# A change to a kernel

A Trainium2 kernel in raw Bass. Each change is traced through the code before it is run; then its result is given, and at the end why.

## The inputs

From the reference program:

~~~python
kernel_name = 'mk_decoder_postln_d1_seqx_r4_e5bc86'
~~~

The reference program's inputs, by name, type and shape:

~~~text
x: float32 [4, 512, 512]
ctx_1024: float32 [4, 512, 256]
L0_attn_wq: float32 [512, 2048]
L0_attn_wk: float32 [512, 2048]
L0_attn_wv: float32 [512, 2048]
L0_attn_conv_q_w: float32 [2048, 4]
L0_attn_conv_k_w: float32 [2048, 4]
L0_attn_conv_v_w: float32 [2048, 4]
L0_attn_A_log: float32 [16]
L0_attn_dt_bias: float32 [2048]
L0_attn_proxy_w: float32 [128, 128]
L0_attn_unc_w: float32 [512, 64]
L0_attn_head_embed: float32 [16, 4]
L0_attn_mlp_w1: float32 [8, 32]
L0_attn_mlp_b1: float32 [32]
L0_attn_mlp_w2: float32 [32, 32]
L0_attn_mlp_b2: float32 [32]
L0_attn_bb_w: float32 [32]
L0_attn_bb_b: float32 [1]
L0_attn_bd_w: float32 [32]
L0_attn_bd_b: float32 [1]
L0_attn_lam_w: float32 [32]
L0_attn_lam_b: float32 [1]
L0_attn_ab_w: float32 [32]
L0_attn_ab_b: float32 [1]
L0_attn_ad_w: float32 [32]
L0_attn_ad_b: float32 [1]
L0_attn_g1_w: float32 [512, 128]
L0_attn_g2_w: float32 [128, 2048]
L0_attn_g2_b: float32 [2048]
L0_attn_onorm_w: float32 [128]
L0_attn_wo: float32 [2048, 512]
L0_xattn_in_proj_w: float32 [512, 256]
L0_xattn_conv_w: float32 [512, 4]
L0_xattn_conv_b: float32 [512]
L0_xattn_x_proj_w: float32 [48, 512]
L0_xattn_dt_proj_w: float32 [512, 16]
L0_xattn_dt_proj_b: float32 [512]
L0_xattn_A_log: float32 [512, 16]
L0_xattn_D: float32 [512]
L0_ffn_Wg: float32 [1408, 512]
L0_ffn_Wu: float32 [1408, 512]
L0_ffn_Wd: float32 [512, 1408]
L0_ffn_Wr: float32 [8, 512]
L0_ffn_Ag: float32 [8, 16, 512]
L0_ffn_Bg: float32 [8, 1408, 16]
L0_ffn_Au: float32 [8, 16, 512]
L0_ffn_Bu: float32 [8, 1408, 16]
L0_ffn_Ad: float32 [8, 16, 1408]
L0_ffn_Bd: float32 [8, 512, 16]
~~~

## The kernel

This version passes the check below. Parts that the changes do not touch are left out, as marked.

~~~python
import math
from contextlib import ExitStack
import concourse.bass as bass
from concourse import mybir
F32 = mybir.dt.float32
I32 = mybir.dt.int32
ALU = mybir.AluOpType
ACT = mybir.ActivationFunctionType
AX_X = mybir.AxisListType.X
P = 128
B, T, D = 4, 512, 512
DC = D // P
TT = T // P
H = 16
BINS = 64
HID = 32
EPS = 1e-6
NORM_EPS = 1e-5
LEVELS = 7
DI, DS, DR, CTX = 512, 16, 16, 256
# ... lines 21 to 28 left out
P_K, P_V, P_Q = 0, 1, 2
SLOW, FAST = 0, 1
NEG_K, QUERY = 0, 1
PAIRS = 2 * TT
C_G2B, C_BIAS1, C_DECAY = 12, 13, 14
UNITS = H * B
FINE = 5
BW = 32
HB = BW // 2
# ... lines 38 to 41 left out
S_K, S_V, S_VH, S_ERR = range(4)
# ... lines 43 to 47 left out
def compact(ap, h):
    return ap.rearrange("p x (s h) -> p x s h", h=h)
def sums_of(level, rates=slice(0, 2)):
# ... lines 51 to 57 left out
    def has(self, ahead):
        return 0 <= self.n + ahead < UNITS
    def due(self, ahead, per, count):
        return per * (self.n + ahead) + count
    def head_due(self, ahead, per, count):
        return per * ((self.n + ahead) // B) + count
    def head(self, ahead):
        return (self.n + ahead) // B
    def batch(self, ahead):
        return (self.n + ahead) % B
    def ring(self, ahead, size):
        return (self.n + ahead) % size
def need(engine, semaphore, value):
    if value > 0:
        engine.wait_ge(semaphore, value)
# ... lines 73 to 75 left out
def attn_stage(nc, io):
    with ExitStack() as ctx:
        def sb(name, shape, dt=F32):
            return ctx.enter_context(nc.sbuf_tensor("a_" + name, shape, dt))
        spent = io.setdefault("spent", [])
        def sem(name):
            spent.append(ctx.enter_context(nc.semaphore("a_" + name)))
            return spent[-1]
        pb = ctx.enter_context(nc.psum_tensor("a_pb", [P, 8, 512], F32))
        sum_w = sb("sum_w", [P, P + SUMS])
# ... lines 86 to 97 stand in the diff
        w1_diag = sb("w1_diag", [TT * 4, P])
# ... lines 99 to 105 left out
        taps = sb("taps", [P, 3, 4])
# ... lines 107 to 109 left out
        acc = sb("acc", [P, 3, T])
# ... lines 111 to 114 left out
        junk = sb("junk", [P, 2, TT, P])
        gram = sb("gram", [P, TT, 2, BW])
        dots = sb("dots", [P, TT, 2])
        vvh = sb("vvh", [P, TT])
# ... lines 119 to 124 stand in the diff
        feats_t = sb("feats_t", [TT * 4, P])
# ... lines 126 to 138 left out
        nq = sb("nq", [P, 2, 2, 2, T])
        ks = sb("ks", [P, 2, 2, T])
        apt_fine = sb("apt_fine", [P, PAIRS, 2, BW])
        apt = sb("apt", [P, 2, PAIRS, P])
# ... lines 143 to 151 left out
        state = sb("state", [P, 2, P])
# ... lines 153 to 169 stand in the diff
        r_psum = pb[:, RU, 0:2 * P].rearrange("p (r t) -> p r t", r=2)
# ... lines 171 to 173 left out
        o_psum = r_psum[:, SLOW]
# ... lines 175 to 178 left out
        x_psum = pb[:, INV, PAIRS * HB:2 * PAIRS * HB].rearrange("p (i t) -> p i t", i=PAIRS)
# ... lines 180 to 192 left out
        def fine_psum(level):
            return pb[:, level % 2, 0:2 * PAIRS * HB].rearrange("p (i k t) -> p i k t", i=PAIRS, k=2)
        def lo_hi(pair):
            lo = slice(2 * BW * pair, 2 * BW * pair + BW)
            return lo, slice(lo.stop, lo.stop + BW)
        def block_of(g):
# ... lines 199 to 205 stand in the diff
            sem("v_turned"), sem("v_kept"), sem("vhat"), sem("v_squared"), sem("vh_squared"))
        err_ready, vvh_ready, err_squared = sem("err_ready"), sem("vvh_ready"), sem("err_squared")
        gram_sum, gram_kept, dots_ready = sem("gram_sum"), sem("gram_kept"), sem("dots_ready")
# ... lines 209 to 223 left out
        kt_sum, kt_ready, r_sum, r0_ready, r_ready = (
# ... lines 225 to 232 stand in the diff
        const_in, zeroed, soft, bias_sum, bias_kept = (
# ... lines 234 to 254 left out
        with nc.Block() as block:
            @block.sync
            def _(sp):
# ... lines 258 to 260 left out
                def slot(s):
# ... lines 262 to 295 left out
                        rows_of(R_QUERY, 48)
# ... lines 297 to 304 stand in the diff
                            sp.dma_start(g2[:], io["g2"][s.head(-3) + 1]).then_inc(g2_in, 16)
                    if s.has(3) and s.batch(3) == B - 1 and s.n + 3 < UNITS - 1:
                        for i, landed in ((P_K, wk_in), (P_V, wv_in)):
                            hold(projected, s.due(3, 3, i + 1))
                            sp.dma_start(w_qkv[:, i], io["w_qkv"][s.head(3) + 1][:, i]).then_inc(landed, 16)
                sp.dma_start(w_qkv[:, P_K], io["w_qkv"][0][:, P_K]).then_inc(wk_in, 16)
                sp.dma_start(x_t[:, :, 0:T], io["x_t"][:, :, 0:T]).then_inc(x_in[0], 16)
                sp.dma_start(head_cols[:, 0:H, 0:13], io["head_cols"]).then_inc(const_in, 16)
                sp.dma_start(w_qkv[:, P_V], io["w_qkv"][0][:, P_V]).then_inc(wv_in, 16)
                for dst, src in ((small[:], "small"), (sum_w[:], "sum_w"), (proxy[:], "proxy"), (eye[:], "eye"),
# ... lines 315 to 317 left out
                    sp.dma_start(dst, io[src]).then_inc(const_in, 16)
                sp.dma_start(w_qkv[:, P_Q], io["w_qkv"][0][:, P_Q]).then_inc(wq_in, 16)
# ... lines 320 to 322 left out
                over_units(slot)
# ... lines 324 to 330 stand in the diff
            @block.tensor
            def _(pe):
                def project(s, ahead, i, k):
                    b = s.batch(ahead)
# ... lines 335 to 440 left out
                def recur_odd(s, c):
                    m2, chunk = s.ring(-1, 2), slice(c * P, (c + 1) * P)
                    pe.wait_ge(u_ready, s.due(-1, TT, c + 1))
                    if c == 0:
                        pe.wait_ge(apt_spread, s.due(-1, 1, 1))
# ... lines 446 to 456 stand in the diff
                        pe.wait_ge(kt_ready, s.due(-1, TT - 1, c + 1))
                        need(pe, state_ready, s.due(-1, TT - 1, c))
                        for rate in (SLOW, FAST):
                            mm = nc.tensor.matmul(s_psum[:, rate], kt_sb[:, rate], u_sb[:, rate],
# ... lines 461 to 516 left out
                def gram_kq(s):
                    pe.wait_ge(silued, s.due(2, 3, P_Q + 1))
                    pe.wait_ge(vh_squared, s.due(2, 1, 1))
                    for t in range(TT):
                        for g in range(BLOCKS):
                            at = slice(t * P + g * BW, t * P + (g + 1) * BW)
                            mm = nc.tensor.matmul(gram_psum[block_of(g), t], kq[:, s.ring(2, 4), NEG_K, at],
# ... lines 524 to 535 stand in the diff
                    nc.tensor.matmul(rows_psum, vals[:].rearrange("p q c -> p (q c)"), sum_w[:],
                                     start=True, stop=True).then_inc(rows_sum, 1)
                def gate_logits(s):
                    pe.wait_ge(g2_in, s.head_due(-3, 16, 16))
                    if s.has(2):
                        pe.wait_ge(convolved, s.due(2, 3, P_Q + 1))
                    need(pe, gate_ready, s.due(-3, 1, 0))
                    b = s.batch(-3)
                    nc.tensor.matmul(pb[:, KQ_BANK], g2[:], g_t[:, b * T:(b + 1) * T],
# ... lines 545 to 552 stand in the diff
# ... lines 553 to 609 left out
                def slot(s):
# ... lines 611 to 629 left out
                    if late.has(0):
# ... lines 631 to 638 stand in the diff
                        project(late, 3, P_K, 0)
                    if s.n == UNITS + 1:
# ... lines 641 to 755 left out
            def _(act):
# ... lines 757 to 797 left out
                def scale_r0(s):
# ... lines 799 to 801 left out
                    for rate in (SLOW, FAST):
                        last = nc.scalar.activation(r_sb[:, rate], v_tok[:, s.ring(-1, 4), 0], ACT.Copy,
                                                    scale=beta_v[:, s.ring(-1, 4), rate, 0:1])
                    last.then_inc(r0_ready, 1)
                def copy_kt(s, c):
                    act.wait_ge(kt_sum, s.due(-1, TT - 1, c + 1))
                    need(act, s_sum, s.due(-1, TT - 1, c))
                    nc.scalar.copy(kt_sb[:], kt_psum).then_inc(kt_ready, 1)
                def hide_1(s):
                    if s.batch(1) == 0:
                        head_col(bias1, s, 1, C_BIAS1)
                    act.wait_ge(hid1_sum, s.due(1, 1, 1))
# ... lines 814 to 827 stand in the diff
                    nc.scalar.activation(hid2[:], hop, ACT.Silu, bias=small[:, 5:6]).then_inc(hid2_ready, 1)
                def tanh_t(s):
                    act.wait_ge(z_ready, s.due(1, 1, 1))
                    need(act, vals_ready, s.due(1, 1, 0))
                    nc.scalar.activation(t_out[:], z_out[:], ACT.Tanh, scale=0.5).then_inc(t_ready, 1)
# ... lines 833 to 878 left out
                def copy_ks(s):
                    need(act, kt_sum, s.due(-1, TT - 1, TT - 1))
                    act.wait_ge(silued, s.due(1, 3, P_K + 1))
                    odd = right(kq[:, s.ring(1, 4), NEG_K:NEG_K + 1], 1)
                    nc.scalar.copy(right(ks[:, s.ring(1, 2)], 1), spread(odd, [P, 2, T // 2, 1])).then_inc(ks_ready, 1)
                def log_err(s):
# ... lines 885 to 893 stand in the diff
                    lo, hi = lo_hi(0)
                    nc.scalar.copy(x_half[hi, :, lo], xy32_psum[hi])
# ... lines 896 to 908 left out
                def exp_e1(s):
                    act.wait_ge(rows_in, s.due(1, 48, 16))
                    need(act, nq_decayed, s.due(0, LEVELS, 1))
                    nc.scalar.activation(e1[:], rows[:, R_AMP:6], ACT.Exp, scale=decay[:]).then_inc(e1_ready, 1)
                def exp_tot(s):
                    if s.batch(1) == 0:
                        head_col(decay, s, 1, C_DECAY)
                    act.wait_ge(sums_in, s.due(1, 16, 16))
# ... lines 917 to 926 stand in the diff
                        last = nc.scalar.copy(y_inv[0:P // 2, s.ring(0, 2), pairs_of(rate), P // 2:P],
                                              y64_psum[half_of(rate)])
                    last.then_inc(y64_ready, 1)
                def copy_feats(s):
                    act.wait_ge(feats_sum, s.due(2, 1, 1))
                    need(act, hid1_sum, s.due(2, 1, 0))
                    nc.scalar.copy(feats_t[:], hop[0:TT * 4]).then_inc(feats_kept, 1)
                def ssm_first(step):
                    v_bank = pb[:, V_BANK]
                    if step < ET:
                        act.wait_ge(first_projected, step + 1)
                        nc.scalar.activation(first_tap[:, step], v_bank, ACT.Copy,
                                             scale=first_cols[:, step, 3:4]).then_inc(first_tapped, 1)
# ... lines 940 to 976 left out
                def slot(s):
# ... lines 978 to 1002 left out
                    if s.n == UNITS + 1:
# ... lines 1004 to 1009 stand in the diff
# ... lines 1010 to 1012 left out
                    if s.n == UNITS + 1:
# ... lines 1014 to 1021 stand in the diff
# ... lines 1022 to 1034 left out
                    if s.n == UNITS + 1:
                        ssm_first(FIRST_DT + 1)
# ... lines 1037 to 1043 stand in the diff
                        copy_32(late)
# ... lines 1045 to 1068 left out
                    if late.has(0):
# ... lines 1070 to 1077 stand in the diff
                        ssm_first(FIRST_EXP)
# ... lines 1079 to 1104 left out
                    if s.has(2):
                        tap(s, 2, P_Q)
                    if s.n == UNITS - 1:
# ... lines 1108 to 1119 stand in the diff
                nc.scalar.activation(cols[:, 10], cols[:, 10], ACT.Ln, bias=1.0).then_inc(soft, 1)
# ... lines 1121 to 1123 left out
            def _(dve):
# ... lines 1125 to 1141 stand in the diff
                    dve.wait_ge(silued, s.due(1, 3, P_K + 1))
                    need(dve, kt_sum, s.due(-1, TT - 1, TT - 1))
                    even = left(kq[:, s.ring(1, 4), NEG_K:NEG_K + 1], 1)
                    nc.vector.tensor_tensor(left(ks[:, s.ring(1, 2)], 1), spread(even, [P, 2, T // 2, 1]),
                                            right(e1[:], 1), ALU.mult).then_inc(ks_decayed, 1)
                def decay_nq(s, level):
                    hs, n2 = 1 << level, s.ring(0, 2)
# ... lines 1149 to 1175 left out
                def keep(s, level):
# ... lines 1177 to 1185 left out
                    nc.vector.copy_predicated(
                        right(apt_fine[:].rearrange("p i k t -> p (i k) t"), hs),
                        spread(compact(mask_u[:, level:level + 1], hs), [P, 2 * PAIRS, HB // hs, hs]),
                        compact(src.rearrange("p i k t -> p (i k) t"), hs)).then_inc(kept, 1)
                def grow(s, level):
                    hs = 1 << level
                    dve.wait_ge(x_sum, s.due(0, FINE - 1, level))
# ... lines 1193 to 1200 stand in the diff
                    dve.wait_ge(vals_ready, s.due(0, 1, 1))
                    need(dve, apt_spread, s.due(-1, 1, 1))
                    dve.sem_inc(passed, 1)
# ... lines 1204 to 1206 left out
                def seed_y(s):
                    dve.wait_ge(y_reset, s.due(0, 1, 1))
# ... lines 1209 to 1217 stand in the diff
                    dve.wait_ge(s_sum, s.due(-1, TT - 1, c + 1))
# ... lines 1219 to 1247 left out
                def dot_vvh(s):
# ... lines 1249 to 1251 left out
                    for t in range(TT):
                        last = nc.vector.tensor_tensor_reduce(
# ... lines 1254 to 1277 stand in the diff
                    nc.vector.reciprocal(invs[:], dens[:]).then_inc(invs_ready, 1)
                def prepare_nq(s, kind):
                    free, count, landed = ((r_sum, TT - 1, 32), (o_sum, TT, 48))[kind]
                    dve.wait_ge(silued, s.due(1, 3, P_Q + 1))
                    dve.wait_ge(rows_in, s.due(1, 48, landed))
                    need(dve, free, s.due(-1, count, count))
                    part = nq[:, s.ring(1, 2), kind]
# ... lines 1285 to 1324 left out
                def slot(s):
# ... lines 1326 to 1331 left out
                        keep(late, 1)
# ... lines 1333 to 1339 stand in the diff
                    if s.n == UNITS:
# ... lines 1341 to 1348 left out
                        residual(late, 1)
# ... lines 1350 to 1355 stand in the diff
                    if late.has(2):
# ... lines 1357 to 1372 left out
                        gate_o(late)
# ... lines 1374 to 1379 stand in the diff
                    if late.has(0):
                        keep(late, 4)
# ... lines 1382 to 1394 stand in the diff
                        ssm_first(2)
                    if late.has(1):
# ... lines 1397 to 1402 stand in the diff
                        first_ks(late)
                    if late.has(1):
                        prepare_nq(late, QUERY)
# ... lines 1406 to 1412 stand in the diff
                        ssm_first(3)
                    if s.n == UNITS - 1:
# ... lines 1415 to 1426 left out
                for i in range(3):
                    nc.vector.tensor_copy(taps[:, i], head_cols[:, 0, 4 * i:4 * i + 4]).then_inc(taps_ready, 1)
                for src, dst in ((small[:, 6:11], cols[:, 5, 0:5]), (small[:, 11:16], b_out[:])):
                    for o, base, delta, op in ((0, 0, 1, ALU.subtract), (1, 0, 1, ALU.add),
# ... lines 1431 to 1437 stand in the diff
                dve.wait_ge(zeroed, 1)
                nc.vector.tensor_scalar(head_cols[:, 0:H, C_G2B], head_cols[:, 0:H, C_G2B], 0.5, None, ALU.mult)
# ... lines 1440 to 1445 left out
            def _(pool):
# ... lines 1447 to 1473 left out
                def norms_dens(s):
# ... lines 1475 to 1487 left out
                    pool.sem_inc(passed, 1)
# ... lines 1489 to 1491 left out
                    nc.gpsimd.tensor_scalar(dens[:, 2], dens[:, 2], EPS, None, ALU.add).then_inc(dens_ready, 1)
                    b = s.batch(2)
                    pool.wait_ge(ent_ready, 1 if s.n == -2 else 2)
# ... lines 1495 to 1500 stand in the diff
                    need(pool, o_sum, s.due(-2, TT, TT))
                    pool.sem_inc(passed, 1)
# ... lines 1503 to 1531 left out
                def reset_y(s):
                    if s.has(0):
                        pool.drain()
                        pool.wait_ge(xy32_sum, s.due(0, 1, 1))
                        pool.sem_inc(passed, 1)
                    nc.gpsimd.tensor_copy(y_fine[:], spread(eye[:].unsqueeze(1), [P, PAIRS, BW])).then_inc(y_reset, 1)
                def slot(s):
                    late = s.at(-1)
                    if late.has(1):
# ... lines 1541 to 1546 stand in the diff
# ... lines 1547 to 1549 left out
                    if late.has(1):
# ... lines 1551 to 1558 stand in the diff
                over_units(slot)
def norm_deviation(act, stats, eps_col, var_ready, dev_ready, due):
    act.wait_ge(var_ready, due)
    act.activation(stats[:, :, 6:7], stats[:, :, 7:8], ACT.Sqrt, bias=eps_col[:]).then_inc(dev_ready, 1)
# ... lines 1563 to 1575 left out
        last = dve.tensor_scalar(out[:, i], sums[:, i], stats[:, i, 8:9], stats[:, i, 6:7],
                                 ALU.subtract, ALU.mult)
    return last
def ssm_block_stage(nc, io):
    with ExitStack() as ctx:
        def sb(name, shape):
            return ctx.enter_context(nc.sbuf_tensor("m_" + name, shape, F32))
        def ps(name, shape):
            return ctx.enter_context(nc.psum_tensor("m_" + name, list(shape), F32))
        def sem(name):
            return ctx.enter_context(nc.semaphore("m_" + name))
        ROWS, LEAD = 3, 4
# ... lines 1588 to 1593 stand in the diff
# ... lines 1594 to 1596 left out
        cols = sb("cols", [P, ET, 4 + 1 + 1 + 1 + DS])
# ... lines 1598 to 1614 left out
        w_o = io["big"][:, 0:H * D].rearrange("p (h d) -> p h d", h=H)
        o_t = io["big"][:, H * D:].rearrange("p (q h t) -> p q h t", q=2, h=H)
# ... lines 1617 to 1627 left out
        MEAN, VAR, DEV, SHIFT = 8, 9, 10, 11
# ... lines 1629 to 1634 stand in the diff
        neg_a_ready = sem("neg_a_ready")
        projected = sem("projected")
        tapped = sem("tapped")
        convolved = sem("convolved")
# ... lines 1639 to 1698 left out
        with nc.Block() as block:
# ... lines 1700 to 1705 stand in the diff
                sp.dma_start(ident[:], io["ident"]).then_inc(weights, 16)
# ... lines 1707 to 1763 left out
            def _(pe):
                pe.wait_ge(weights, 16 * 6)
                def prepare(b, step):
# ... lines 1767 to 1786 left out
                    else:
                        pe.wait_ge(dbl_ready, b)
                        pe.wait_ge(convolved, done + ET)
# ... lines 1790 to 1794 left out
                def project(b, tt, head):
# ... lines 1796 to 1802 stand in the diff
                    mm = nc.tensor.matmul(p_o[:], o_t[:, q % 2, head], w_o[:, head], start=(head == 0), stop=(head == H - 1),
                                          skip_group_check=True)
                    if head == H - 1:
# ... lines 1806 to 1884 left out
            def _(act):
# ... lines 1886 to 1963 left out
                def decay(j):
# ... lines 1965 to 1969 left out
                    if row >= 2 and et == 0:
# ... lines 1971 to 1982 stand in the diff
# ... lines 1983 to 2181 left out
def mlp_stage(nc, io):
    with ExitStack() as ctx:
        def sb(name, shape, dt=F32):
            return ctx.enter_context(nc.sbuf_tensor("f_" + name, shape, dt))
        def sem(name):
            return ctx.enter_context(nc.semaphore("f_" + name))
        pb = ctx.enter_context(nc.psum_tensor("f_pb", [P, 8, 512], F32))
        ident, w_r, before = io["ident_sb"], io["w_r_sb"], io["before_sb"]
        eps_col = sb("eps_col", [P, 1])
# ... lines 2191 to 2205 left out
        gate = sb("gate", [P, 3, T])
# ... lines 2207 to 2256 left out
        stored = sem("stored")
# ... lines 2258 to 2480 left out
def layouts(inputs, np):
    a = {k.replace("L0_", ""): np.asarray(v) for k, v in inputs.items()}
    def pack(x):
        return np.ascontiguousarray(x)
# ... lines 2485 to 2487 left out
        return pack(np.kron(np.eye(TT, dtype=np.float32), x))
    ident = np.eye(P, dtype=np.float32)
# ... lines 2490 to 2504 left out
    out["w1_embed"] = pack(np.tile(a["attn_mlp_w1"][4:8], (1, B)))
    out["embed_t"] = pack(a["attn_head_embed"].T)
    out["small"] = pack(np.concatenate([
        np.tile(a["attn_mlp_w1"][0:4].T, (B, 1)),
# ... lines 2509 to 2517 stand in the diff
    out["w_qkv"] = pack(np.concatenate([heads, np.zeros_like(heads[:1])]))
    out["g2"] = pack(a["attn_g2_w"].reshape(P, H, P).transpose(1, 0, 2))
# ... lines 2520 to 2526 left out
    for level in range(FINE):
# ... lines 2528 to 2546 left out
    out["before"] = pack(np.tile(np.tril(np.ones((E, E), np.float32), -1)[None], (P, 1, 1)))
# ... lines 2548 to 2554 left out
    io = {n: nc.dram_tensor("in_" + n, a.shape, mybir.dt.from_np(a.dtype), kind="ExternalInput").ap()
          for n, a in arrays.items()}
# ... lines 2557 to 2559 left out
        io[name] = nc.dram_tensor(name, shape, F32, kind="Internal").ap()
# ... lines 2561 to 2574 left out
~~~

## The check

Each version is built for the chip and then run in the instruction-level simulator with its race detector on. The run must end, and the outputs must be finite and agree with the reference within bounds. A version can fail by a data race, a semaphore race, a deadlock, NaN or inf, wrong values, a read of memory that it has not written, or a refusal by the build. The simulator fills memory that was never written with NaN and refuses most reads of bytes that still belong to an earlier tile.

## Change 1, to the kernel above

~~~diff
--- before.py
+++ after.py
@@ -86,12 +86,9 @@
         ident = sum_w[:, 0:P]
         eye = sb("eye", [P, BW])
         eye_i = sb("eye_i", [P, BW], I32)
-        mean_w = sb("mean_w", [P, P])
-        eps_col = sb("eps_col", [P, 1])
-        onorm_half = sb("onorm_half", [P, 1])
         mask_u = sb("mask_u", [P, FINE, HB], I32)
         mask_l = sb("mask_l", [P, FINE, HB], I32)
-        small = sb("small", [P, 49])
+        small = sb("small", [P, 48])
         x_t = io["shared"]
         g_t = sb("g_t", [P, B * T])
         head_cols = sb("head_cols", [P, H + 1, 15])
@@ -119,6 +116,7 @@
         squares = sb("squares", [P, 4, TT])
         norms = sb("norms", [P, 4, TT])
         halves = sb("halves", [P, 4, TT])
+        minus_halves = sb("minus_halves", [P, TT])
         dens = sb("dens", [P, 3, TT])
         invs = sb("invs", [P, 3, TT])
         feats = sb("feats", [P, TT, 4])
@@ -153,17 +151,17 @@
         r_sb = sb("r_sb", [P, 2, P])
         u_sb = sb("u_sb", [P, 2, P])
         kt_sb = sb("kt_sb", [P, 2, P])
-        o_t = sb("o_t", [P, 4, T])
-        o_sq = sb("o_sq", [P, T])
-        logs_o = sb("logs_o", [P, T])
-        rroot_rows = sb("rroot_rows", [P, T])
+        o_tok = sb("o_tok", [P, 4, TT, P])
+        o_even = sb("o_even", [P, TT, P])
+        o_out = sb("o_out", [P, 2, T])
+        o_squares = sb("o_squares", [P, 3, TT])
         lgs = nq[:].rearrange("p n k r t -> p (n k r t)")[:, 0:3 * B * TT * BINS].rearrange("p (q i n) -> p q i n", q=3, n=BINS)
-        g1 = o_sq[:].rearrange("p (k c) -> p k c", k=DC)
-        unc = logs_o[:, 0:DC * BINS].rearrange("p (k n) -> p k n", k=DC)
-        w1_embed = logs_o[0:4, DC * BINS:DC * BINS + P]
-        embed_t = logs_o[0:4, DC * BINS + P:DC * BINS + P + H]
-        cols = rroot_rows[:, 0:12 * B * TT].rearrange("p (q i) -> p q i", q=12)
-        chunk_rows = rroot_rows[:, 12 * B * TT:12 * B * TT + TT]
+        g1 = o_even[:]
+        unc = o_out[:, 0, 0:DC * BINS].rearrange("p (k n) -> p k n", k=DC)
+        w1_embed = o_out[0:4, 0, DC * BINS:DC * BINS + P]
+        embed_t = o_out[0:4, 0, DC * BINS + P:DC * BINS + P + H]
+        cols = o_out[:, 1, 0:12 * B * TT].rearrange("p (q i) -> p q i", q=12)
+        chunk_rows = o_out[:, 1, 12 * B * TT:12 * B * TT + TT]
         gate = sb("gate", [P, T])
         KQ_BANK, V_BANK, INV, RU, KT_S, HOP = 2, 3, 4, 5, 6, 7
         v_psum = pb[:, V_BANK].rearrange("p (c t) -> p c t", c=TT)
@@ -199,7 +197,7 @@
             return slice(g * BW, (g + 1) * BW)
         wk_in, wv_in, wq_in, g2_in = sem("wk_in"), sem("wv_in"), sem("wq_in"), sem("g2_in")
         rows_out, rows_in, sums_in = sem("rows_out"), sem("rows_in"), sem("sums_in")
-        o_stored = (sem("o_stored0"), sem("o_stored1"), sem("o_stored2"), sem("o_stored3"))
+        o_stored = (sem("o_stored0"), sem("o_stored1"))
         projected = sem("projected")
         taps_ready, tapped, convolved, silued = sem("taps_ready"), sem("tapped"), sem("convolved"), sem("silued")
         v_turned, v_kept, vhat, v_squared, vh_squared = (
@@ -225,8 +223,9 @@
             sem("kt_sum"), sem("kt_ready"), sem("r_sum"), sem("r0_ready"), sem("r_ready"))
         u_sum, u_ready, o_sum, o_kept, s_sum, state_ready = (
             sem("u_sum"), sem("u_ready"), sem("o_sum"), sem("o_kept"), sem("s_sum"), sem("state_ready"))
-        o_squared, mean_sum, mean_logged, rroot_ready = (
-            sem("o_squared"), sem("mean_sum"), sem("mean_logged"), sem("rroot_ready"))
+        o_squared, rroot_ready, o_scaled, o_turned = (
+            sem("o_squared"), sem("rroot_ready"), sem("o_scaled"), sem("o_turned"))
+        tap_added, grown = sem("tap_added"), sem("grown")
         gate_sum, gate_ready, o_ready = sem("gate_sum"), sem("gate_ready"), sem("o_ready")
         cleared, passed = sem("cleared"), sem("passed")
         x_in = [sem(f"x_in{b}") for b in range(B)]
@@ -297,8 +296,8 @@
                     if s.has(-3):
                         hold(o_ready, s.due(-3, 1, 1))
                         b = s.batch(-3)
-                        sp.dma_start(io["attn_o"][s.head(-3)][:, b * T:(b + 1) * T], o_t[:, s.ring(-3, 4)]
-                                     ).then_inc(o_stored[s.ring(-3, 4)], 16)
+                        sp.dma_start(io["attn_o"][s.head(-3)][:, b * T:(b + 1) * T], o_out[:, s.ring(-3, 2)]
+                                     ).then_inc(o_stored[s.ring(-3, 2)], 16)
                         if b == B - 1 and s.n - 3 < UNITS - 1:
                             hold(gate_sum, s.due(-3, 1, 1))
                             hold(g2_in, s.head_due(-3, 16, 16))
@@ -324,7 +323,7 @@
                 sp.wait_ge(first_dbl_ready, 1)
                 sp.dma_start(io["ssm_bc"][0], first_dbl[DR:]).then_inc(first_dbl_stored, 16)
                 for stored in o_stored:
-                    sp.wait_ge(stored, 16 * UNITS // 4)
+                    sp.wait_ge(stored, 16 * UNITS // 2)
                 for landed in (wk_in, wv_in, wq_in):
                     sp.wait_ge(landed, 16 * H)
                 sp.wait_ge(first_dbl_stored, 16)
@@ -446,11 +445,11 @@
                         pe.wait_ge(kept_32, s.due(-1, 1, 1))
                         pe.wait_ge(kept_64, s.due(-1, 1, 1))
                     for rate in (SLOW, FAST):
-                        mm = nc.tensor.matmul(o_psum, u_sb[:, rate], apt[:, m2, rate * TT + c],
+                        mm = nc.tensor.matmul(o_psum, apt[:, m2, rate * TT + c], u_sb[:, rate],
                                               start=(rate == SLOW), stop=(rate == FAST and c == 0))
                     if c:
                         for rate in (SLOW, FAST):
-                            mm = nc.tensor.matmul(o_psum, state[:, rate], nq[:, m2, QUERY, rate, chunk],
+                            mm = nc.tensor.matmul(o_psum, nq[:, m2, QUERY, rate, chunk], state[:, rate],
                                                   start=False, stop=(rate == FAST))
                     mm.then_inc(o_sum, 1)
                     if c < TT - 1:
@@ -524,12 +523,14 @@
                                                   kq[:, s.ring(2, 4), :, at], start=True, stop=True,
                                                   tile_position=(0, g * BW))
                     mm.then_inc(gram_sum, 1)
-                def mean_square(s):
-                    pe.wait_ge(o_squared, s.due(-2, 1, 1))
+                def turn_o(s):
+                    pe.wait_ge(o_scaled, s.due(-3, 1, 1))
                     if s.has(1):
                         pe.wait_ge(z_ready, s.due(1, 1, 1))
                         pe.wait_ge(rows_kept, s.due(1, 1, 1))
-                    nc.tensor.matmul(pb[:, HOP], mean_w[:], o_sq[:], start=True, stop=True).then_inc(mean_sum, 1)
+                    for t in range(TT):
+                        mm = nc.tensor.transpose(pb[:, HOP, t * P:(t + 1) * P], o_even[:, t], ident)
+                    mm.then_inc(o_turned, 1)
                 def turn_rows(s):
                     pe.wait_ge(vals_ready, s.due(1, 1, 1))
                     need(pe, dots_ready, s.due(1, 1, 1))
@@ -545,8 +546,8 @@
                                      start=True, stop=True).then_inc(gate_sum, 1)
                 def turn_feats(s):
                     pe.wait_ge(feats_ready, s.due(2, 1, 1))
-                    if s.has(-2):
-                        pe.wait_ge(mean_logged, s.due(-2, 1, 1))
+                    if s.has(-3):
+                        pe.wait_ge(o_ready, s.due(-3, 1, 1))
                     nc.tensor.matmul(hop[0:TT * 4], feats[:].rearrange("p c f -> p (c f)"), ident,
                                      start=True, stop=True).then_inc(feats_sum, 1)
                 def hidden_1(s):
@@ -631,8 +632,8 @@
                         w_fine_sum(late, 2)
                     if late.has(-1):
                         recur_odd(late, 1)
-                    if late.has(-2):
-                        mean_square(late)
+                    if late.has(-3):
+                        turn_o(late)
                     if late.has(0):
                         products(late, 4)
                     if late.has(3):
@@ -814,14 +815,23 @@
                     need(act, hid2_sum, s.due(1, 1, 0))
                     nc.scalar.activation(hid1[:], hop, ACT.Silu, bias=bias1[:]).then_inc(hid1_ready, 1)
                 def square_o(s):
+                    act.drain()
                     act.wait_ge(o_kept, s.due(-2, TT, TT))
-                    need(act, mean_sum, s.due(-2, 1, 0))
-                    nc.scalar.activation(o_sq[:], o_t[:, s.ring(-2, 4)], ACT.Square).then_inc(o_squared, 1)
+                    need(act, rroot_ready, s.due(-2, 1, 0))
+                    for t in range(TT):
+                        last = nc.scalar.activation(junk[:, 0, t], o_tok[:, s.ring(-2, 4), t], ACT.Square,
+                                                    accum_out=o_squares[:, 0, t:t + 1])
+                    last.then_inc(o_squared, 1)
+                def scale_o(s):
+                    act.wait_ge(rroot_ready, s.due(-3, 1, 1))
+                    need(act, o_turned, s.due(-3, 1, 0))
+                    for t in range(TT):
+                        last = nc.scalar.activation(o_even[:, t], o_tok[:, s.ring(-3, 4), t], ACT.Copy,
+                                                    scale=o_squares[:, 2, t:t + 1])
+                    last.then_inc(o_scaled, 1)
                 def copy_o(s, c):
                     act.wait_ge(o_sum, s.due(-1, TT, c + 1))
-                    if c == 0 and s.has(-5):
-                        act.wait_ge(o_stored[s.ring(-1, 4)], stored_due(s))
-                    nc.scalar.copy(o_t[:, s.ring(-1, 4), c * P:(c + 1) * P], o_psum).then_inc(o_kept, 1)
+                    nc.scalar.copy(o_tok[:, s.ring(-1, 4), c], o_psum).then_inc(o_kept, 1)
                 def hide_2(s):
                     act.wait_ge(hid2_sum, s.due(1, 1, 1))
                     need(act, out_sum, s.due(1, 1, 0))
@@ -885,9 +895,6 @@
                     act.wait_ge(normed, s.due(2, 1, 1))
                     need(act, feats_sum, s.due(2, 1, 0))
                     nc.scalar.activation(feats[:, :, 3], norms[:, S_ERR], ACT.Ln, bias=1.0).then_inc(l1p_ready, 1)
-                def log_mean(s):
-                    act.wait_ge(mean_sum, s.due(-2, 1, 1))
-                    nc.scalar.activation(logs_o[:], pb[:, HOP], ACT.Ln, bias=eps_col[:]).then_inc(mean_logged, 1)
                 def copy_xy32(s):
                     act.wait_ge(xy32_sum, s.due(0, 1, 1))
                     need(act, w_sum, s.due(-1, 6, 6))
@@ -917,10 +924,6 @@
                     need(act, state_ready, s.due(-1, TT - 1, TT - 1))
                     nc.scalar.activation(tot[:, s.ring(1, 2)], amp_sums[:], ACT.Exp,
                                          scale=decay[:]).then_inc(tot_ready, 1)
-                def root_rows(s):
-                    act.drain()
-                    need(act, o_ready, s.due(-2, 1, 0))
-                    nc.scalar.activation(rroot_rows[:], logs_o[:], ACT.Exp, scale=-0.5).then_inc(rroot_ready, 1)
                 def copy_y64(s):
                     act.wait_ge(y64_sum, s.due(0, 1, 1))
                     for rate in (SLOW, FAST):
@@ -1004,6 +1007,8 @@
                         ssm_first(FIRST_DBL)
                     if late.has(1):
                         tanh_t(late)
+                    if late.has(-3):
+                        scale_o(late)
                     if late.has(-1):
                         copy_kt(late, 1)
                     if late.has(2):
@@ -1014,8 +1019,6 @@
                         ssm_first(FIRST_DT)
                     if late.has(-1):
                         copy_u(late, 1)
-                    if late.has(-2):
-                        square_o(late)
                     if late.has(1):
                         copy_rows(late)
                     if late.has(-1):
@@ -1037,7 +1040,7 @@
                     if late.has(-1):
                         copy_u(late, 2)
                     if late.has(-2):
-                        log_mean(late)
+                        square_o(late)
                     if late.has(-1):
                         copy_o(late, 2)
                     if late.has(0):
@@ -1070,8 +1073,6 @@
                         copy_64(late)
                     if s.has(-1):
                         scale_r0(s)
-                    if late.has(-2):
-                        root_rows(late)
                     if s.n == UNITS + 2:
                         ssm_first(FIRST_LN)
                     if s.n == UNITS + 1:
@@ -1108,12 +1109,10 @@
                         ssm_first(1)
                     if s.has(1):
                         hide_1(s)
-                def stored_due(s):
-                    return 16 * ((s.n - 5) // 4 + 1)
                 act.wait_ge(const_in, 16 * CONSTANTS)
-                nc.scalar.activation(cols[:, 8], small[:, 17:33], ACT.Exp)
-                nc.scalar.activation(cols[:, 9], small[:, 33:49], ACT.Relu)
-                nc.scalar.activation(cols[:, 10], small[:, 33:49], ACT.Abs)
+                nc.scalar.activation(cols[:, 8], small[:, 16:32], ACT.Exp)
+                nc.scalar.activation(cols[:, 9], small[:, 32:48], ACT.Relu)
+                nc.scalar.activation(cols[:, 10], small[:, 32:48], ACT.Abs)
                 act.drain()
                 nc.scalar.activation(cols[:, 10], cols[:, 10], ACT.Exp, scale=-1.0)
                 act.drain()
@@ -1125,17 +1124,17 @@
                 def load_taps(s, ahead, i):
                     nc.vector.tensor_copy(taps[:, i].unsqueeze(1), head_cols[:, bass.ds(s.head(ahead) + 1, 1), 4 * i:4 * i + 4]
                                           ).then_inc(taps_ready, 1)
-                def convolve(s, ahead, i):
-                    dve.wait_ge(tapped, s.due(ahead, 3, i + 1))
+                def convolve(s, ahead, i, d):
+                    if d == 1:
+                        dve.wait_ge(tapped, s.due(ahead, 3, i + 1))
+                    else:
+                        dve.wait_ge(tap_added, s.due(ahead, 6, 2 * i + d - 1))
                     src = pb[:, V_BANK if i == P_V else KQ_BANK]
-                    for d in range(1, 4):
-                        last = nc.vector.scalar_tensor_tensor(acc[:, i, d:T], src[:, 0:T - d], taps[:, i, 3 - d:4 - d],
-                                                              acc[:, i, d:T], ALU.mult, ALU.add)
-                        if d < 3:
-                            dve.drain()
-                    last.then_inc(convolved, 1)
-                    if s.batch(ahead) == B - 1:
-                        dve.drain()
+                    last = nc.vector.scalar_tensor_tensor(acc[:, i, d:T], src[:, 0:T - d], taps[:, i, 3 - d:4 - d],
+                                                          acc[:, i, d:T], ALU.mult, ALU.add)
+                    last.then_inc(convolved if d == 3 else tap_added, 1)
+                    if d == 3 and s.batch(ahead) == B - 1:
+                        dve.wait_ge(convolved, s.due(ahead, 3, i + 1))
                         load_taps(s, ahead, i)
                 def first_ks(s):
                     dve.wait_ge(e1_ready, s.due(1, 1, 1))
@@ -1193,8 +1192,9 @@
                     dve.sem_inc(passed, 1)
                     nc.vector.copy_predicated(
                         left(x_fine[:], hs), spread(compact(mask_l[:, level:level + 1], hs), [P, PAIRS, HB // hs, hs]),
-                        compact(x_psum, hs))
-                    dve.drain()
+                        compact(x_psum, hs)).then_inc(grown, 1)
+                def turn_x(s, level):
+                    dve.wait_ge(grown, s.due(0, FINE, level + 1))
                     nc.vector.transpose(y_fine[:].rearrange("p i t -> p (i t)"),
                                         x_fine[:].rearrange("p i t -> p (i t)")).then_inc(xy_ready, 1)
                 def set_diag(s):
@@ -1209,9 +1209,9 @@
                     dve.sem_inc(passed, 1)
                     nc.vector.copy_predicated(
                         right(y_fine[:], 1), spread(compact(mask_u[:, 0:1], 1), [P, PAIRS, HB, 1]),
-                        compact(fine_psum(0)[:, :, NEG_K], 1))
+                        compact(fine_psum(0)[:, :, NEG_K], 1)).then_inc(grown, 1)
                 def turn_x0(s):
-                    dve.drain()
+                    dve.wait_ge(grown, s.due(0, FINE, 1))
                     nc.vector.transpose(x_fine[:].rearrange("p i t -> p (i t)"),
                                         y_fine[:].rearrange("p i t -> p (i t)")).then_inc(xy_ready, 1)
                 def new_state(s, c):
@@ -1254,24 +1254,26 @@
                             junk[:, 1, t], v_tok[:, s.ring(2, 4), t], v_psum[:, t], 1.0, 0.0, ALU.mult, ALU.add,
                             vvh[:, t:t + 1])
                     last.then_inc(vvh_ready, 1)
-                def gram_dots(s):
+                def gram_pick(s):
                     dve.wait_ge(gram_sum, s.due(2, 1, 1))
+                    need(dve, dots_ready, s.due(2, 1, 0))
                     nc.vector.tensor_tensor(
                         gram[:].rearrange("p c k t -> p (c k) t"), gram_psum.rearrange("p c k t -> p (c k) t"),
                         spread(eye[:].unsqueeze(1), [P, 2 * TT, BW]), ALU.mult).then_inc(gram_kept, 1)
-                    dve.drain()
+                def gram_dots(s):
+                    dve.wait_ge(gram_kept, s.due(2, 1, 1))
                     need(dve, normed, s.due(2, 1, 0))
                     need(dve, vals_ready, s.due(2, 1, 0))
                     nc.vector.tensor_reduce(dots[:].rearrange("p c k -> p (c k)"),
                                             gram[:].rearrange("p c k t -> p (c k) t"), AX_X, ALU.add
                                             ).then_inc(dots_ready, 1)
                 def gate_o(s):
-                    dve.wait_ge(rroot_ready, s.due(-3, 1, 1))
-                    o = o_t[:, s.ring(-3, 4)]
-                    nc.vector.scalar_tensor_tensor(o, o, onorm_half[:], rroot_rows[:], ALU.mult, ALU.mult)
-                    dve.drain()
+                    dve.wait_ge(o_turned, s.due(-3, 1, 1))
                     dve.wait_ge(gate_ready, s.due(-3, 1, 1))
-                    nc.vector.scalar_tensor_tensor(o, gate[:], 1.0, o, ALU.add, ALU.mult).then_inc(o_ready, 1)
+                    if s.has(-5):
+                        dve.wait_ge(o_stored[s.ring(-3, 2)], 16 * ((s.n - 3) // 2))
+                    nc.vector.scalar_tensor_tensor(o_out[:, s.ring(-3, 2)], gate[:], 1.0, pb[:, HOP],
+                                                   ALU.add, ALU.mult).then_inc(o_ready, 1)
                 def invert(s):
                     dve.wait_ge(dens_ready, s.due(2, 1, 1))
                     need(dve, vals_ready, s.due(2, 1, 0))
@@ -1333,7 +1335,11 @@
                     if late.has(0):
                         decay_nq(late, 1)
                     if late.has(2):
-                        convolve(late, 2, P_Q)
+                        convolve(late, 2, P_Q, 1)
+                    if late.has(2):
+                        convolve(late, 2, P_Q, 2)
+                    if late.has(2):
+                        convolve(late, 2, P_Q, 3)
                     if s.n == -1:
                         lower(1)
                         sum_widths(1)
@@ -1350,6 +1356,8 @@
                     if late.has(0):
                         grow(late, 1)
                     if late.has(0):
+                        turn_x(late, 1)
+                    if late.has(0):
                         keep(late, 2)
                     if late.has(0):
                         decay_nq(late, 3)
@@ -1374,6 +1382,8 @@
                     if late.has(0):
                         grow(late, 2)
                     if late.has(0):
+                        turn_x(late, 2)
+                    if late.has(0):
                         decay_nq(late, 5)
                     if late.has(-1):
                         new_state(late, 2)
@@ -1382,13 +1392,21 @@
                     if late.has(-1):
                         residual(late, 3)
                     if late.has(2):
+                        gram_pick(late)
+                    if late.has(2):
                         gram_dots(late)
                     if late.has(0):
                         grow(late, 3)
+                    if late.has(0):
+                        turn_x(late, 3)
                     if s.has(0):
                         set_diag(s)
                     if late.has(3):
-                        convolve(late, 3, P_K)
+                        convolve(late, 3, P_K, 1)
+                    if late.has(3):
+                        convolve(late, 3, P_K, 2)
+                    if late.has(3):
+                        convolve(late, 3, P_K, 3)
                     if s.n == -1:
                         lower(2)
                     if s.n == UNITS:
@@ -1397,6 +1415,8 @@
                         prepare_nq(late, NEG_K)
                     if late.has(0):
                         grow(late, 4)
+                    if late.has(0):
+                        turn_x(late, 4)
                     if late.has(0):
                         decay_nq(late, 6)
                     if late.has(1):
@@ -1406,7 +1426,11 @@
                     if late.has(2):
                         invert(late)
                     if s.has(2):
-                        convolve(s, 2, P_V)
+                        convolve(s, 2, P_V, 1)
+                    if s.has(2):
+                        convolve(s, 2, P_V, 2)
+                    if s.has(2):
+                        convolve(s, 2, P_V, 3)
                     if s.n == -1:
                         sum_widths(2)
                     if s.n == UNITS:
@@ -1431,7 +1455,6 @@
                                                (3, 3, 4, ALU.subtract), (4, 3, 4, ALU.add)):
                         nc.vector.tensor_tensor(dst[:, o:o + 1], src[:, base:base + 1], src[:, delta:delta + 1], op)
                     nc.vector.tensor_copy(dst[:, 2:3], src[:, 2:3])
-                nc.vector.tensor_scalar(onorm_half[:], small[:, 16:17], 0.5, None, ALU.mult)
                 dve.drain()
                 nc.vector.tensor_tensor(wo_diag[:], spread(cols[:, 5, 0:5].unsqueeze(2), [P, 5, TT]),
                                         spread(chunk_rows.unsqueeze(1), [P, 5, TT]), ALU.mult)
@@ -1495,6 +1518,15 @@
                     need(pool, feats_sum, s.due(2, 1, 0))
                     pool.sem_inc(passed, 1)
                     nc.gpsimd.tensor_copy(feats[:, :, 0], ent[:, b * TT:(b + 1) * TT])
+                def root_o(s):
+                    pool.drain()
+                    pool.wait_ge(o_squared, s.due(-2, 1, 1))
+                    need(pool, o_scaled, s.due(-2, 1, 0))
+                    pool.sem_inc(passed, 1)
+                    nc.gpsimd.tensor_scalar(o_squares[:, 1], o_squares[:, 0], 1.0 / P, NORM_EPS, ALU.mult, ALU.add)
+                    pool.drain()
+                    nc.gpsimd.tensor_tensor(o_squares[:, 2], o_squares[:, 1], minus_halves[:], ALU.pow)
+                    pool.drain().then_inc(rroot_ready, 1)
                 def spread_apt(s):
                     pool.wait_ge(kept, s.due(0, FINE, FINE))
                     pool.wait_ge(diag_set, s.due(0, 1, 1))
@@ -1541,6 +1573,8 @@
                         gates_vals(late)
                     if late.has(0):
                         spread_apt(late)
+                    if late.has(-2):
+                        root_o(late)
                     if late.has(2):
                         norms_dens(late)
                     if late.has(0):
@@ -1551,8 +1585,7 @@
                         reset_y(late)
                 nc.gpsimd.memset(head_cols[:, H], 0.0)
                 nc.gpsimd.memset(head_cols[:, 0:H, 13:15], 0.0)
-                nc.gpsimd.memset(mean_w[:], 1.0 / P)
-                nc.gpsimd.memset(eps_col[:], NORM_EPS)
+                nc.gpsimd.memset(minus_halves[:], -0.5)
                 pool.drain().then_inc(zeroed, 1)
                 pool.wait_ge(const_in, 16 * CONSTANTS)
                 pool.wait_ge(cleared, 1)
@@ -1588,6 +1621,7 @@
         N = ET * DS
         ident, w_r, before = io["ident_sb"], io["w_r_sb"], io["before_sb"]
         eps_col = sb("eps_col", [P, 1])
+        onorm = sb("onorm", [P, 2])
         ctx_t = io["soon"][:, 0:4 * T].rearrange("p (q k t) -> p q k t", q=2, k=2)
         w_in = io["soon"][:, 4 * T:].rearrange("p (k d) -> p k d", k=2)
         x2_t_0 = io["soon"][:, 0:4 * T].rearrange("p (k t) -> p k t", k=DC)
@@ -1629,6 +1663,9 @@
         weights = sem("weights")
         cols_in = sem("cols_in")
         o_weights = sem("o_weights")
+        w_o_ready = sem("w_o_ready")
+        onorm_in = sem("onorm_in")
+        half_ready = sem("half_ready")
         ctx_in = [sem(f"ctx_in{i}") for i in range(2)]
         o_in = [sem(f"o_in{i}") for i in range(2)]
         x_in = sem("x_in")
@@ -1700,6 +1737,7 @@
             @block.sync
             def _(sp):
                 sp.dma_start(cols[:], io["ssm_cols"]).then_inc(cols_in, 16)
+                sp.dma_start(onorm[:, 0:1], io["onorm"]).then_inc(onorm_in, 16)
                 for q in range(ROWS):
                     sp.dma_start(b_rows[:, q], spread(io["ssm_bc"][0, q:q + 1], [P, T])).then_inc(b_in[q], 16)
                     sp.dma_start(c_rows[:, q], spread(io["ssm_bc"][0, DS + q:DS + q + 1], [P, T])).then_inc(c_in[q], 16)
@@ -1796,7 +1834,7 @@
                     q = b * TT + tt
                     if head == 0:
                         if q == 0:
-                            pe.wait_ge(o_weights, 16)
+                            pe.wait_ge(w_o_ready, 4)
                         pe.wait_ge(o_in[q % 2], 16 * (q // 2 + 1))
                         if q:
                             pe.wait_ge(o_added, q)
@@ -1971,12 +2009,22 @@
                         act.wait_ge(scanned, row - 1)
                     nc.scalar.activation(da[:, row % 2, et, 1:T], delta[:, b % 2, et, 1:T], ACT.Exp,
                                          scale=neg_a[:, et, n:n + 1]).then_inc(da_ready, 1)
+                def scale_w_o(part):
+                    if part == 0:
+                        act.wait_ge(onorm_in, 16)
+                        nc.scalar.activation(onorm[:, 1:2], onorm[:, 0:1], ACT.Copy, scale=0.5).then_inc(half_ready, 1)
+                        act.wait_ge(half_ready, 1)
+                        act.wait_ge(o_weights, 16)
+                    heads = slice(part * H // 4, (part + 1) * H // 4)
+                    nc.scalar.activation(w_o[:, heads], w_o[:, heads], ACT.Copy, scale=onorm[:, 1:2]).then_inc(w_o_ready, 1)
                 for j in range(LEAD):
                     decay(j)
                 for b in range(B):
                     for i in range(N):
                         if b * N + i + LEAD < B * N:
                             decay(b * N + i + LEAD)
+                        if b == 0 and 4 <= i < 12 and i % 2 == 0:
+                            scale_w_o((i - 4) // 2)
                         step = ahead(b, i, ACT_STEPS)
                         if step is not None:
                             prepare(b + 1, step)
@@ -2509,9 +2557,9 @@
         np.tile(np.stack([a["attn_mlp_b1"], a["attn_mlp_b2"]], 1), (B, 1)),
         np.tile(np.stack([a["attn_" + n + "_w"] for n in ("bb", "bd", "lam", "ab", "ad")], 1), (B, 1)),
         np.tile(np.stack([a["attn_" + n + "_b"] for n in ("bb", "bd", "lam", "ab", "ad")], 1), (P, 1)),
-        a["attn_onorm_w"][:, None],
         np.tile(a["attn_A_log"][None, :], (P, 1)),
         a["attn_dt_bias"].reshape(H, P).T], axis=1))
+    out["onorm"] = pack(a["attn_onorm_w"][:, None])
     taps = [a["attn_conv_" + n + "_w"].reshape(H, P, 4) for n in "kvq"]
     out["head_cols"] = pack(np.concatenate(taps + [a["attn_g2_b"].reshape(H, P, 1)], axis=2).transpose(1, 0, 2))
     heads = np.stack([a["attn_w" + n].reshape(DC, P, H, P).transpose(2, 1, 0, 3) for n in "kvq"], axis=2)
~~~

### Trace

1. The hunks in order.
- Buffers: `mean_w`, `eps_col`, `onorm_half` go. `small` becomes 48 wide. `minus_halves` is new. `o_t`, `o_sq`, `logs_o`, `rroot_rows` become `o_tok`, `o_even`, `o_out`, `o_squares`, with the startup aliases moved.
- Semaphores: `o_stored` has two entries. `mean_sum` and `mean_logged` go. `o_scaled`, `o_turned`, `tap_added`, `grown` come.
- SP: stores from `o_out` ring 2; final wait `16 * UNITS // 2`.
- PE: output operands swapped; `turn_o` replaces `mean_square` in HOP; `turn_feats` waits on `o_ready`.
- ACT: `square_o` moved, `scale_o` new, `log_mean` and `root_rows` gone, `small` columns shifted.
- DVE: `convolve`, `grow`, `gram_dots` split; `gate_o` is one instruction reading HOP.
- Pool: `root_o`, a memset of `minus_halves`.
- SSM stage: `onorm`, `scale_w_o`, three semaphores. Layouts: `onorm` leaves `small`.

2. Aliases. `cols` takes 12·4·4 = 192 floats of `o_out[:, 1]`, and `chunk_rows` floats 192 to 195. `unc` takes 0 to 255 of `o_out[:, 0]`, `w1_embed` 256 to 383, `embed_t` 384 to 399. All lie inside 512. `g1` is `o_even[:]`, [P,4,128], the former shape. First overwrites come no earlier than unit 0 of `scale_o` and `gate_o`. Bytes per partition: removed 8192+3·2048+512+8+4; added 8192+2048+4096+48+16. The attention total shrinks; the SSM stage gains 8 bytes.

3. `small`: the removed column was 16, so A_log moves from 17:33 to 16:32 and dt_bias from 33:49 to 32:48. The reads follow, and columns 5 to 15 stay put.

4. Output math. A matmul gives `lhsT.T @ rhs` (the Trainium skill, "TensorE: Matmul & The Clock Gate"). `apt` as stationary and `u_sb` as moving give [token, value]; `nq[..., chunk]` with `state` gives the same layout. The start flags are unchanged. `copy_o` stores chunk c in `o_tok[:, ring, c]`, so a token's norm is a free-axis sum, as `accum_out` computes.

5. `o_tok` reuse. Unit u is copied at late = u+1, squared at u+2, scaled at u+3. Unit u+4 is copied at late = u+5. PE waited for `o_scaled` in `turn_o` of unit u before the `o_sum` of unit u+4. The reuse is ordered.

6. Norm chain. `square_o` waits for `o_kept` and for u earlier `rroot_ready`, so the old sums are free. `root_o` waits for `o_squared` u+1 and `o_scaled` u, so column 2 is free. It forms mean + NORM_EPS and raises it to -0.5, drains between, and signals on a drain. `scale_o` waits for `rroot_ready` u+1 and `o_turned` u. Is `junk[:, 0]` shared with another engine? DVE's printed use is `junk[:, 1]`; the remaining users are left out. The `act.drain()` orders earlier ACT writes.

7. Could `root_o` close a cycle? Pool runs `gates_vals`, `spread_apt`, `root_o`, `norms_dens`. `root_o` needs `square_o`, which stands after `copy_u(late, 2)` on ACT. A cycle would need ACT to wait, directly or through another engine, on Pool work queued behind `root_o`, such as `norms_dens`, as in `log_err` through `normed`, before `square_o`. The call of `log_err` is left out. `norms_dens` already stood behind `spread_apt`, which needs `keep(late, 4)`, after `gate_o` on DVE; a late position on ACT fits this, but it is not shown.

8. HOP. `turn_o` writes four 128-column transposes, the full bank, after `z_ready` and `rows_kept`. `gate_o` waits for `o_turned` and reads it as its only PSUM tensor. `turn_feats` waits for `o_ready` u+1. Does that wait deadlock? `feats_ready` depends on Pool work after `spread_apt`, hence on DVE past `gate_o`. `gate_o`'s own waits need PE only up to `turn_o`, preceded by `recur_odd(late, 1)` and `w_fine_sum(late, 2)`, whose DVE inputs `residual(late, 1)` and `turn_x(late, 1)` precede `gate_o`. No cycle is seen.

9. HOP at the tail, UNITS = 64. From late = 62, `late.has(2)` is false and `turn_feats` stops. Can `turn_o` overwrite what `gate_o` still reads? Up to late = 64 the recurrence makes PE wait on DVE work queued after the previous `gate_o`, such as `residual(late, 3)`. At late = 66, `turn_o` of unit 63 waits only for `o_scaled` 64, and `scale_o` names no `o_ready`. The gate activation overwrites `gate`, which `gate_o` of unit 62 reads, so it needs `o_ready` 63; if it stands before `scale_o` on ACT the order follows. Its lines are left out, so this remains the open point.

10. `o_out` ring. `gate_o` of unit u waits for `16 * ((s.n - 3) // 2)` = 16·(u//2). Unit 2 waits 16, unit 3 waits 16, unit 63 waits 496. Each slot carries 32 stores, total 512 = 16·64//2. One store per slot semaphore is in flight, so increments do not mix.

11. `convolve`. `tap_added` gets two per tensor, six per unit. Unit 0 P_K: d=2 waits 1, d=3 waits 2. P_V: 3 and 4. P_Q: 5 and 6. Unit 1 P_K: 7 and 8. Queue order in a slot is Q of unit n+1, K of n+2, V of n+2, so counts ascend K, V, Q. `load_taps` waits for `convolved`, so all tap reads are over. These waits replace the drains.

12. `grown`. `seed_y` gives 5n+1, `grow` levels 1 to 4 give 5n+2 to 5n+5. `turn_x0` waits 5n+1 and `turn_x` waits 5n+level+1. They match. `gram_pick` waits for the previous `dots_ready`, and `gram_dots` for its own `gram_kept`. The drains lost there are matched by waits on the youngest DVE result. The one lost in `gate_o` protected its own pair, now one instruction.

13. SSM stage. `onorm[:, 0:1]` is loaded under `onorm_in`; ACT halves it, waits `half_ready`, waits `o_weights`. Parts at i = 4, 6, 8, 10 cover heads 0:4, 4:8, 8:12, 12:16 and give `w_o_ready` 4, which PE awaits. The partition of `w_o` is the value index inside a head, which is the index of `attn_onorm_w`; the factor 0.5 is kept once. Can PE block before ACT reaches i = 10? ACT at i = 10 issues `decay(14)`, row 3, needing `scanned` 2. Where PE first calls `project` is left out, so a stall there is possible but not shown.

14. Operands. The DVE outputs are in SBUF, Pool touches only SBUF, and PE writes fp32 to PSUM. Attention semaphores net to zero; the SSM stage adds three.

15. Weighing. Counts, layouts and math close. The riskiest new access is the HOP overwrite by `turn_o`: the body closes it by `pe.wait_ge(o_ready, s.due(-3, 1, 1))` in `turn_feats`, and the last unit rests on the gate activation's position. Next come the unseen place of `log_err` and the first `project`. No printed line leads to a failure, so a pass is forecast with moderate confidence.

Verdict before the run: it passes the check (chance of passing: 75 in 100).

### Result

The version failed with a data race.

~~~text
PsumBankConflict: PSUM bank conflict (core 0): PE WRITE(a_pb) and the earlier DVE READ(a_pb) both use PSUM bank 7, partitions 0-31, and nothing orders them: the earlier instruction is DVE instruction #4455 and engine PE is only synchronized with DVE instructions through #4454.
Prior Instruction I-67419 : DVE TensorScalarPtr wait:S[a_o_stored0]>=496 out=[dt.float32@a_o_out_set:[[1024, 128], [1, 512]]] in=[dt.float32@a_gate_set:[[512, 128], [1, 512]], 1, dt.float32@a_pb_set+3584:[[4096, 128], [1, 512]]] op0=AluOpType.add reverse0=False op1=AluOpType.mult reverse1=False apply_transpose=False is_tensor_scalar_addr=False is_scalar_tensor_tensor=True is_tensor_tensor_scan=False negate_second_output=False  update:S[a_o_ready]++1
Current Instruction I-47165 :  PE Matmult wait:S[a_o_scaled]>=64 out=[dt.float32@a_pb_set+3584:[[4096, 128], [1, 128]]] in=[dt.float32@a_sum_w_set:[[255, 128], [1, 128]], dt.float32@a_o_even_set:[[512, 128], [1, 128]]] start_tensor_calc=True stop_tensor_calc=True is_transpose=True tile_size=(128, 128) tile_position=(0, 0) 
~~~

## Trying a fix

Step 9 named this open point. `o_stored0` at 496 marks DVE's `gate_o` of unit 62, and `o_scaled` at 64 marks PE's `turn_o` of unit 63. Bank 7 is HOP, which `turn_o` must not write before `o_ready` reaches 63.

~~~diff
--- before.py
+++ after.py
@@ -526,4 +526,5 @@
                 def turn_o(s):
                     pe.wait_ge(o_scaled, s.due(-3, 1, 1))
+                    need(pe, o_ready, s.due(-3, 1, 0))
                     if s.has(1):
                         pe.wait_ge(z_ready, s.due(1, 1, 1))
~~~

For unit u the new wait asks for `o_ready` of u, which `gate_o` of u-1 completes; for unit 63 that is 63. Earlier `turn_feats` already waited for this count where it ran, and `gate_o` of u-1 needs only `turn_o` of u-1 and its gate, so no cycle is likely. The SSM stage was not shown to run: `w_o_ready` against the first `project` remains the main risk. Chance of passing: 82 in 100.

The patched version passed the check.

The run bears out the diagnosis: the patched version passed, SSM stage included, though it was not run on a chip. The patch cures the fault. Before the tail `turn_feats` already imposes this order, so the new wait adds an order only in the tail. One correction: "needs only `turn_o` of u-1 and its gate" omits the wait on `o_stored` under `if s.has(-5)` and the DVE work queued ahead of `gate_o`. The places of `gate_logits` and of the gate activation, on which the estimate of no cycle also rests, are in left-out lines.

## Why change 1 failed

The next writer of a PSUM bank's quadrant on another engine has to be ordered after the last reader there. Before the change the reader was ACT's `log_mean`, and `mean_square` waited for `o_squared`, signalled by an ACT instruction queued behind that read. The Trainium skill ("PSUM — Partial Sum Buffer") says the hardware does not arbitrate: an overlap raises `PSUM_COLLISION` and can corrupt the read. A chip is exposed whenever the two overlap in time.

The trace in hindsight. Step 9 found the pair, the slot and the missing wait, then left the matter open on a supposed rescue: that the gate activation of unit 63, ordered behind `gate_o` of unit 62, stood before `scale_o`. Nothing printed supported that position, and the run refuted the rescue.

The printed chain could be followed back. `scale_o` waits for `rroot_ready` and `o_turned`, `root_o` for `o_squared` and `o_scaled`, and `square_o` for `o_kept` and `rroot_ready`. `gate_logits` waits for `gate_ready` of the preceding unit, which reaches only up to the input of `gate_o` 62, not its read. None of these links counts that read.

Step 15 then gave its own finding too little weight with "No printed line leads to a failure". Its statement that the wait in `turn_feats` closes the body is right, and so is step 9's account up to late = 64.

To carry over. When a change moves the last reader of a reused PSUM bank to another engine, check that the next writer is ordered after that read, by the reader's own semaphore or by another wait that can pass only after the read, and follow the order through the drain slots where `has(...)` switches other waits off.
